# A change to a kernel

A Trainium2 kernel in raw Bass. Each change is traced through the code before it is run; then its result is given, and at the end why.

## The inputs

From the reference program:

~~~python
kernel_name = 'mk_vit_tower_d2_tok_img1024_r4_d8ce14'
~~~

The reference program's inputs, by name, type and shape:

~~~text
x: float32 [16, 3, 96, 96]
L0_tok_W_lin: float32 [256, 768]
L0_tok_b_lin: float32 [256]
L0_tok_class_token: float32 [1, 1, 256]
L0_tok_position_embeddings: float32 [1, 37, 256]
L0_attn_w_q: float32 [256, 1024]
L0_attn_w_k: float32 [256, 1024]
L0_attn_w_v: float32 [256, 1024]
L0_attn_w_o: float32 [1024, 256]
L0_attn_rel_bias_table: float32 [32, 16]
L0_ffn_router_w: float32 [7, 256]
L0_ffn_w_gate: float32 [7, 256, 1024]
L0_ffn_w_up: float32 [7, 256, 1024]
L0_ffn_w_down: float32 [7, 1024, 256]
L0_ffn_sw_gate: float32 [1, 256, 1024]
L0_ffn_sw_up: float32 [1, 256, 1024]
L0_ffn_sw_down: float32 [1, 1024, 256]
L1_attn_W_delta: float32 [256, 256]
L1_attn_b_delta: float32 [256]
L1_attn_W_value: float32 [256, 256]
L1_attn_b_value: float32 [256]
L1_ffn_W_r: float32 [256, 256]
L1_ffn_W_k: float32 [256, 256]
L1_ffn_W_v: float32 [256, 256]
L1_ffn_mu_r: float32 [256]
L1_ffn_mu_k: float32 [256]
~~~

## The kernel

This version passes the check below. Parts that the changes do not touch are left out, as marked.

~~~python
import math
from contextlib import ExitStack
import numpy as np
import concourse.bass as bass
from concourse import mybir
F32 = mybir.dt.float32
F32R = mybir.dt.float32r
ACT = mybir.ActivationFunctionType
ALU = mybir.AluOpType
AX = mybir.AxisListType
P = 128
B = 16
# ... lines 13 to 29 left out
C = 2
NC = N // C
BC = B // C
NPC = BC * NP
PAIRS = B // 2
PPC = PAIRS // C
# ... lines 36 to 57 left out
BACK = KH * C - FRONT
# ... lines 59 to 63 left out
def vit_tower(nc, patches, w_lin, par, const, table, w_q, w_k, w_v, w_o, w_gate, w_up, w_down, w_l1, rconst, out):
    ctx = ExitStack()
    with ctx:
# ... lines 67 to 88 left out
        zero = sb("zeros", P)
# ... lines 90 to 95 left out
        ps = ctx.enter_context(nc.psum_tensor("ps", [P, 8, 512], F32))
        xrows = nc.dram_tensor("expert_rows", (XROWS, D), F32).ap()
        yrows = nc.dram_tensor("expert_out", (ZROW + P, D), F32).ap()
        PW = KF * NPC * C
# ... lines 100 to 141 left out
            return x_h[:, 0:KD * D], x_l[:, 0:KD * D]
        tmp = [vreg[:, o:o + KD * N] for o in [L1W + k * KD * N for k in range(4)] + [0, KD * N]]
        silu_k, prod_k = ptb[:, 2 * NC:4 * NC], sreg[:, 4 * G:4 * G + 2 * NC]
        silu_b, prod_b, wprod_b = (sreg[:, k * 2 * NC:(k + 1) * 2 * NC] for k in range(3))
        route = sreg[:, 1800:3072]
        bias_q = ptb[:, 0:HEADS * T]
        cbe = ptb[:, 0:N]
        ident = cb[:, CB_ID:CB_ID + P]
        XT = [(0, 4, 7, 0), (4, 8, 7, 0), (8, 10, 6, 0)]
        assert XT[-1][1] == TT * KD
        LG0, POS0, CNT0 = 0, 48, 96
        count_i = ctx.enter_context(nc.sbuf_tensor("count_i", [P, 1], mybir.dt.int32))
        row_i = ctx.enter_context(nc.sbuf_tensor("row_i", [P, 3 * TT], mybir.dt.uint32))
        s = {n: sem(n) for n in (
            "d_par d_const d_table d_l1 d_out "
            "const_set pad_set gap_set bias_mm bias_ev d_bias tok_hi tok_lo tok_mm cls_set h_ready "
            "ln_mean ln_xc ln_sq ln_var ln_log ln_rs ln_xn ln_hi ln_lo "
            "v_mm v_ev_act v_ev_dve q_mm k_mm q_ev k_ev sc_mm sc_ev maxed shifted expd summed recip normed "
            "pt_mm pt_ev ctx_mm ctx_hi ctx_lo wo_mm "
            "d_rc d_zero d_zero_y d_rows d_x1 d_x2 xt_mm xt_ok sel_set pos_mm count_set rows_set tokw_set acc_ok acc1_ok "
            "g_mm g_silu g_mul g_hi g_lo xg_mm g_xh g_xl g_y y_ok r_scaled mixed z_ok t_mm "
            "b_mm b_silu b_mul b_hi b_lo b_dn "
            "rt_mm rt_shift rt_exp dve_chain comb_set cb_mm cb_ev "
            "up_lo gu_mm silu_ok gate_mul "
            "weighted cbe_set hid_hi hid_lo dn_mm moe_mm l1_hi l1_lo ra_mm ra_sig "
            "mix_mul mix_ok mix_hi mix_lo mixr_lo rk_mm r_sig k_relu k_sq k_hi k_lo vv_mm gated out_ok out0_ok").split()}
        d_patch = [sem(f"d_patch{i}") for i in range(3)]
        d_w = [sem(f"d_w{i}") for i in range(3)]
        w_hi = [sem(f"w_hi{i}") for i in range(3)]
        w_lo = [sem(f"w_lo{i}") for i in range(3)]
        HALVES = ("g0", "u0", "g1", "u1")
        PARTS = HALVES + ("dn",)
        d_e = {n: sem(f"d_{n}") for n in PARTS}
        hi_e = {n: sem(f"hi_{n}") for n in PARTS}
        lo_e = {n: sem(f"lo_{n}") for n in PARTS}
        d_y = [sem(f"d_y{i}") for i in range(2)]
        d_back = [sem(f"d_back{t}") for t in range(TT)]
        d_late = [sem(f"d_late{t}") for t in range(TT)]
        def bank(k, cols=512, off=0):
            return ps[:, k, off:off + cols]
        def chunk(a, c, width=N):
            return pat(a, c * NC, [width, KD], [1, NC])
        def piece(a, n, rows=KH):
            if n == "dn":
                return a[:, 2 * W1:2 * W1 + rows * D]
            return pat(a[:], (n[0] == "u") * W1 + int(n[1]) * (HID // 2), [HID, KD], [1, HID // 2])
        def tokens(t):
            return min(P, N - t * P)
        def unit(u):
            return (u // KH, u % KH) if u < KH else (1, u - KH + KH * C - FRONT if u < FRONT else u - FRONT)
        def image(half, j, b, a):
            return 8 * half + 4 * j + 2 * b + a
        def tiles8(t):
            return pat(sreg[0:QR, :], (t % 3) * SC, [T2, 8], [1, T])
        def context_of(a, hp, c):
            return pat(a, hp * N + c * NC, [4 * T, 2], [2 * T, 2], [1, 2 * T])
        def context_banks():
            return pat(ps[:, 4, :], 0, [2 * T, 2], [512, 2], [1, 2 * T])
        def v_bank(pair, n):
            return 2 * (pair % 2) + n if pair < PPC else 2 + n
        def qk_bank(n):
            return 4 if n == 1 else 6
        def var_bank(L, c):
            return 6 - 2 * c if L == 1 else 4 + 2 * c
        block = ctx.enter_context(nc.Block())
        @block.sync
        def _(sp):
            for i in range(3):
                for o, x, n in ((wlin_s, w_lin, KF * D // 3), (patch_s, patches, PW // 3)):
                    sp.dma_start(o[:, i * n:(i + 1) * n], x[:, i * n:(i + 1) * n]).then_inc(d_patch[i], 16)
            sp.dma_start(pb[:], par).then_inc(s["d_par"], 16)
            sp.dma_start(cb[:], const).then_inc(s["d_const"], 16)
            sp.dma_start(tb[0:BUCKETS, :], table).then_inc(s["d_table"], 16)
            def part(p):
                return ws[:, p * W1:(p + 1) * W1]
            def rows(w, k):
                return w.rearrange("(k p) n -> p k n", p=P)
            sp.dma_start(part(2).rearrange("p (k n) -> p k n", k=KD), rows(w_v, KD)).then_inc(d_w[2], 16)
            sp.dma_start(part(1).rearrange("p (k n) -> p k n", k=KD), rows(w_k, KD)).then_inc(d_w[1], 16)
            sp.dma_start(part(0).rearrange("p (k n) -> p k n", k=KD), rows(w_q, KD)).then_inc(d_w[0], 16)
            sp.wait_ge(w_lo[2], 1)
            sp.dma_start(part(2).rearrange("p (k n) -> p k n", k=HP), rows(w_o, HP)).then_inc(d_w[2], 16)
            sp.wait_ge(s["bias_ev"], 2)
            sp.wait_ge(s["gap_set"], 1)
            for b2 in range(2):
                sp.dma_start(bias[b2 * RT:b2 * RT + T, :], bias_q[0:T, :]).then_inc(s["d_bias"], 16)
            sp.dma_start(xrows[0:E * SLOTS, :].rearrange("(p r) n -> p (r n)", p=P).rearrange("p (a b) -> p a b", b=P),
                         pat(zero[:], 0, [0, E * SLOTS * D // P // P], [1, P])).then_inc(s["d_zero"], 16)
            sp.dma_start(yrows[YLAST - SLOTS:YLAST, :].rearrange("(p r) n -> p (r n)", p=P).rearrange("p (a b) -> p a b", b=P),
                         pat(zero[:], 0, [0, SLOTS * D // P // P], [1, P])).then_inc(s["d_zero_y"], 16)
            sp.dma_start(yrows[ZROW:ZROW + P, :].rearrange("p (a b) -> p a b", b=P),
                         pat(zero[:], 0, [0, D // P], [1, P])).then_inc(s["d_zero_y"], 16)
            def load(n, e, rows=KH):
                x = e % NX
                if n == "dn":
                    sp.dma_start(piece(ws, n, rows).rearrange("p (k n) -> p k n", k=rows),
                                 w_down[x].rearrange("(k p) n -> p k n", p=P)[:, 0:rows, :]).then_inc(d_e[n], 16)
                else:
                    w, j = (w_gate if n[0] == "g" else w_up), int(n[1])
                    sp.dma_start(piece(ws, n),
                                 w[x].rearrange("(k p) n -> p k n", p=P)[:, :, j * (HID // 2):(j + 1) * (HID // 2)]
                                 ).then_inc(d_e[n], 16)
            def reload(n, e, rows=KH):
                sp.wait_ge(lo_e[n], e)
                load(n, e, rows)
            sp.wait_ge(w_lo[0], 1)
            sp.wait_ge(s["up_lo"], 2)
            load("g0", 0)
            load("g1", 0)
            sp.wait_ge(w_lo[1], 1)
            sp.wait_ge(s["up_lo"], 1)
            load("u0", 0)
            load("u1", 0)
            sp.wait_ge(w_lo[2], 2)
            load("dn", 0)
            for n in HALVES:
                reload(n, 1)
            reload("dn", 1)
            sp.wait_ge(s["d_rows"], 16 * 2 * TT)
            sp.dma_start(x_rows[:, 0:G].rearrange("p (s n) -> p s n", s=ST),
                         xrows[0:SLOTS, :].rearrange("(s p) n -> p s n", p=P)).then_inc(s["d_x1"], 16)
            sp.dma_start(x_rows[:, G:E * G].rearrange("p (s n) -> p s n", n=D),
                         xrows[SLOTS:E * SLOTS, :].rearrange("(s p) n -> p s n", p=P)).then_inc(s["d_x2"], 16)
            for n in HALVES:
                reload(n, 2)
            for e in range(2, E):
                reload("dn", e)
# ... lines 269 to 276 left out
            for c in range(C):
# ... lines 278 to 283 left out
            sp.wait_ge(s["d_out"], 16 * C)
        @block.gpsimd
        def _(pool):
            g = nc.gpsimd
            g.memset(ones[:], 1.0 / D).then_inc(s["const_set"], 1)
            g.memset(zero[:], 0.0).then_inc(s["const_set"], 1)
# ... lines 290 to 363 left out
            with pool.Else():
                def dense_expert(e):
# ... lines 366 to 371 left out
                    def low(u):
                        pool.wait_ge(s["hid_hi"], e * 16 + (u + 1 - BACK))
                        g.tensor_tensor(hid_l[:, (u % 4) * NC:(u % 4 + 1) * NC],
                                        wprod_b[:, (u % 2) * NC:(u % 2 + 1) * NC],
                                        hid_h[:, (u % 4) * NC:(u % 4 + 1) * NC].bitcast(F32),
                                        ALU.subtract).then_inc(s["hid_lo"], 1)
                    weigh(0)
                    for u in range(1, 16):
                        weigh(u)
                        low(u - 1)
                    low(15)
                for i in range(2):
                    g.memset(wprod_b[:, i * NC:(i + 1) * NC], 0.0).then_inc(s["weighted"], 1)
                pool.wait_ge(s["cb_ev"], 2 * E)
                pool.wait_ge(s["weighted"], 2)
                def weighted_expert(e):
                    g.tensor_copy(cbe, cbc[:, bass.ds((e - 1) * N, N)]).then_inc(s["cbe_set"], 1)
                    pool.wait_ge(s["cbe_set"], e)
                    dense_expert(e)
                weighted_expert(1)
                with pool.Fori(2, NX) as e:
                    half_low("u0", e)
                    half_low("u1", e)
                    weighted_expert(e)
                g.memset(small[:, 16:17], 0.0).then_inc(s["xg_mm"], E - 1)
                half_low("u0", NX)
                down_low(NX, KH // 2)
            for c in range(C):
                pool.wait_ge(s["mix_hi"], 2 * c + 2)
                g.tensor_tensor(chunk(xl[:], c), chunk(tmp[2], c), chunk(xh[:], c).bitcast(F32),
                                ALU.subtract).then_inc(s["mixr_lo"], 1)
            pool.wait_ge(s["gated"], 1)
            g.tensor_tensor(chunk(tmp[5], 0), chunk(hT[:], 0), chunk(tmp[2], 0), ALU.add).then_inc(s["out0_ok"], 1)
        @block.scalar
        def _(act):
            a = nc.scalar
            def log_exp_tables():
                a.preload_act_table_set("natural_log_exp_and_others")
            log_exp_tables()
            def w_high(p, n):
                a.activation(wh[:, p * W1:p * W1 + n], ws[:, p * W1:p * W1 + n], ACT.Copy).then_inc(w_hi[p], 1)
            for i in range(3):
                act.wait_ge(d_patch[i], 32)
                for o, x, n in ((wh, wlin_s, KF * D // 3), (patch_h, patch_s, PW // 3)):
                    a.activation(o[:, i * n:(i + 1) * n], x[:, i * n:(i + 1) * n], ACT.Copy).then_inc(s["tok_hi"], 1)
            act.wait_ge(d_w[2], 16)
            w_high(2, W1)
            act.wait_ge(d_w[1], 16)
            w_high(1, W1)
            act.wait_ge(d_w[0], 16)
            act.wait_ge(s["tok_mm"], 4)
            w_high(0, W1)
            def preload(func, j):
                a.activation(small[:, 8 + j:9 + j], eps[:, 0:1], func)
            def square(L, c):
                act.wait_ge(s["ln_xc"], 2 * L + c + 1)
                a.activation(chunk(sq[:], c), chunk(xc[:], c), ACT.Square).then_inc(s["ln_sq"], 1)
            def root(L, c):
                r = rstd[:, c * NC:(c + 1) * NC]
                act.wait_ge(s["ln_var"], 2 * L + c + 1)
                a.activation(r, bank(var_bank(L, c), NC), ACT.Ln, bias=eps[:, 0:1]).then_inc(s["ln_log"], 1)
                act.wait_ge(s["ln_log"], 2 * L + c + 1)
                a.activation(r, r, ACT.Exp, scale=-0.5).then_inc(s["ln_rs"], 1)
            def high(L, c):
                act.wait_ge(s["ln_xn"], 2 * L + c + 1)
# ... lines 437 to 444 stand in the diff
                if L == 2:
                    preload(ACT.Sigmoid, 4)
            act.wait_ge(s["const_set"], 3)
            act.wait_ge(s["pad_set"], 3)
            norm(0)
            def v_evac(pair):
                act.wait_ge(s["v_mm"], 2 * pair + 1)
                a.activation(v_half(pair, 0), ps[0:VR, v_bank(pair, 0), :], ACT.Copy).then_inc(s["v_ev_act"], 1)
            for pair in range(PPC):
                v_evac(pair)
            def q_evac(n):
                hp, c = n // 2, n % 2
                act.wait_ge(s["q_mm"], n + 1)
                if hp >= 2:
                    act.wait_ge(s["sc_mm"], 2 * hp - 2)
                a.activation(qb[:, (hp % 2) * NT + c * NC:(hp % 2) * NT + (c + 1) * NC], bank(qk_bank(n), NC),
                             ACT.Copy).then_inc(s["q_ev"], 1)
            def k_evac(n):
                hp, c = n // 2, n % 2
                act.wait_ge(s["k_mm"], n + 1)
                if hp >= 2:
                    act.wait_ge(s["sc_mm"], 2 * hp - 2)
                a.activation(kb[:, (hp % 2) * N + c * NC:(hp % 2) * N + (c + 1) * NC], bank(qk_bank(n) + 1, NC),
                             ACT.Copy).then_inc(s["k_ev"], 1)
            for n in range(2):
                q_evac(n)
                k_evac(n)
            for t in range(2 * HP + 2):
                if t >= 2:
                    v = t - 2
                    act.wait_ge(s["pt_mm"], v + 1)
                    if v >= 2:
                        act.wait_ge(s["ctx_mm"], v - 1)
                    a.activation(pat(ptb[0:VR, :], (v % 2) * NC, [T, 8], [1, T]),
                                 pat(ps[0:VR, 2, :], 0, [RT, 8], [1, T]), ACT.Copy).then_inc(s["pt_ev"], 1)
                if t + 2 < 2 * HP:
                    q_evac(t + 2)
                    k_evac(t + 2)
                if t == 3:
                    act.wait_ge(d_w[2], 32)
                    w_high(2, W1)
                if t < 2 * HP:
                    act.wait_ge(s["shifted"], t + 1)
                    a.activation(tiles8(t), tiles8(t), ACT.Exp).then_inc(s["expd"], 1)
                if t < 2:
                    v_evac(PPC + 2 * t)
                    v_evac(PPC + 2 * t + 1)
                if t >= 2:
                    act.wait_ge(s["ctx_mm"], v + 1)
                    hp, c = v // 2, v % 2
                    a.activation(context_of(ctx_h, hp, c), context_banks(), ACT.Copy).then_inc(s["ctx_hi"], 1)
            act.dma_start(rcb, rconst).then_inc(s["d_rc"], 16)
            def piece_high(n, e, rows=KH):
                act.wait_ge(d_e[n], e * 16 + 16)
                a.activation(piece(wh, n, rows), piece(ws, n, rows), ACT.Copy).then_inc(hi_e[n], 1)
            piece_high("g0", 0)
            piece_high("g1", 0)
            square(1, 0)
            piece_high("u0", 0)
            piece_high("u1", 0)
            root(1, 0)
# ... lines 506 to 508 left out
            square(1, 1)
            root(1, 1)
# ... lines 511 to 655 left out
            norm(2)
# ... lines 657 to 674 left out
            square(3, 0)
            square(3, 1)
            root(3, 0)
            root(3, 1)
# ... lines 679 to 684 left out
            for c in range(C):
# ... lines 686 to 696 left out
        def _(dve):
# ... lines 698 to 729 left out
            def centre(L, c):
                dve.wait_ge(s["ln_mean"], 2 * L + c + 1)
                v.tensor_tensor(chunk(xc[:], c), chunk(hT[:], c), pat(bank(2 * c), 0, [0, KD], [1, NC]),
                                ALU.subtract).then_inc(s["ln_xc"], 1)
            def normal(L, c):
                dve.wait_ge(s["ln_rs"], 2 * L + c + 1)
                v.tensor_tensor(chunk(xnf[:], c, NT), chunk(xc[:], c), pat(rstd[:], c * NC, [0, KD], [1, NC]),
                                ALU.mult).then_inc(s["ln_xn"], 1)
            def low(L, c):
                dve.wait_ge(s["ln_hi"], 2 * L + c + 1)
                sub(chunk(xl[:], c, NT), chunk(xnf[:], c, NT), chunk(xh[:], c, NT)).then_inc(s["ln_lo"], 1)
            def norm(L):
                centre(L, 0)
                centre(L, 1)
                if L == 0:
                    dve.wait_ge(w_hi[0], 1)
                    w_low(0, W1 // 2)
                for c in range(C):
                    normal(L, c)
                    low(L, c)
                    if L == 0 and c == 0:
                        dve.wait_ge(s["bias_mm"], 1)
                        v.tensor_copy(pat(bias_q[0:T, :], 0, [T, HEADS], [1, 32]),
                                      pat(ps[0:T, 1, :], 0, [1, HEADS], [HEADS, 32])).then_inc(s["bias_ev"], 1)
                        v.tensor_copy(pat(bias_q[0:T, :], 32, [T, HEADS], [1, T - 32]),
                                      pat(ps[0:T, 3, :], 0, [1, HEADS], [HEADS, T - 32])).then_inc(s["bias_ev"], 1)
            norm(0)
# ... lines 757 to 798 left out
                v.tensor_tensor(hT[:, r], hT[:, r], bank(6 - 2 * c + m, NC), ALU.add).then_inc(s["h_ready"], 1)
            add_attention(0)
            add_attention(1)
            centre(1, 0)
# ... lines 803 to 807 left out
            normal(1, 0)
            centre(1, 1)
            low(1, 0)
# ... lines 811 to 815 left out
            normal(1, 1)
# ... lines 817 to 883 left out
            for u in range(FRONT):
# ... lines 885 to 891 left out
                if u == 0:
                    low(1, 1)
# ... lines 894 to 953 left out
                    dve.wait_ge(s["silu_ok"], e * 16 + (u + 1 - BACK))
                    dve.wait_ge(s["weighted"], e * 16 + (u - 15))
                    r = slice((u % 2) * NC, (u % 2 + 1) * NC)
                    v.tensor_tensor(prod_b[:, r], silu_b[:, r], bank(2 * (u % 2) + 1, NC),
                                    ALU.mult).then_inc(s["gate_mul"], 1)
            with dve.If(dve.value_load(count_i[0:1, 0:1]) <= SLOTS):
                def gathered_expert(e):
                    x, final = e - 1, e == E
                    def gate(i):
                        dve.wait_ge(s["g_silu"], x * 4 + (i + 1))
                        v.tensor_tensor(pat(prod_g, (i % 2) * G, [SLOTS, 2], [1, SLOTS]),
                                        pat(silu_g, (i % 2) * G, [SLOTS, 2], [1, SLOTS]),
                                        pat(bank(2 * (i % 2)), SLOTS, [512, 2], [1, SLOTS]),
                                        ALU.mult).then_inc(s["g_mul"], 1)
                    def low(i):
                        dve.wait_ge(s["g_hi"], x * 4 + (i + 1))
                        sub(gh_l[:, i * G:(i + 1) * G], prod_g[:, (i % 2) * G:(i % 2 + 1) * G],
                            gh_h[:, i * G:(i + 1) * G]).then_inc(s["g_lo"], 1)
                    gate(0)
                    low(0)
                    gate(1)
                    low(1)
                    piece_low("g0", e + 1)
                    gate(2)
                    if not final:
                        rows_low(e + 1)
                    low(2)
                    gate(3)
                    low(3)
                    if final:
                        for i in range(4):
                            last_low(i)
                    else:
                        piece_low("g1", e + 1)
                    dve.wait_ge(s["g_y"], e)
                    if e > 2:
                        dve.wait_ge(d_y[e % 2], 16 * ((e - 1) // 2))
                    o = (e % 2) * G + D
                    v.tensor_copy(y_s[:, o:o + D], bank(5, D)).then_inc(s["y_ok"], 1)
                for e in range(1, NX):
                    gathered_expert(e)
                last_low(4)
                for t in range(2):
                    weigh(t)
                back((2, 3, 4))
                dve.wait_ge(s["b_dn"], BACK)
                add_shared(2, s["acc1_ok"])
                add_shared(3, s["acc1_ok"])
                def weigh_late(t):
                    n, o = tokens(t), t * D
                    dve.wait_ge(s["mixed"], t + 1)
                    dve.wait_ge(d_late[t], 16)
                    v.scalar_tensor_tensor(out=back0[0:n, o:o + D], in0=back2[0:n, o:o + D],
                                           scalar=comb[0:n, t * 8 + E - 1:t * 8 + E], in1=back0[0:n, o:o + D],
                                           op0=ALU.mult, op1=ALU.add).then_inc(s["z_ok"], 1)
                def add_routed(m, c):
                    r = slice(m * N + c * NC, m * N + (c + 1) * NC)
                    v.tensor_tensor(hT[:, r], hT[:, r], pat(bank(4 - 2 * m), c * NC, [1, NC]),
                                    ALU.add).then_inc(s["h_ready"], 1)
# ... lines 1013 to 1021 stand in the diff
                dve.wait_ge(s["d_rows"], 16 * 2 * TT)
                dve.wait_ge(s["d_x1"], 16)
                dve.wait_ge(s["d_x2"], 16)
                dve.wait_ge(s["xg_mm"], 1)
                for e in range(E):
                    dve.wait_ge(s["cb_mm"], e + 1)
                    b = 2 * (e % 2)
                    v.tensor_copy(cbc[:, e * N:e * N + 512], bank(b)).then_inc(s["cb_ev"], 1)
                    v.tensor_copy(cbc[:, e * N + 512:(e + 1) * N], bank(b + 1, N - 512)).then_inc(s["cb_ev"], 1)
                dense_expert(1)
                with dve.Fori(2, NX) as e:
                    for n in ("g0", "g1"):
                        piece_low(n, e)
                    dve.wait_ge(hi_e["dn"], e + 1)
                    sub(piece(wl, "dn"), piece(ws, "dn"), piece(wh, "dn")).then_inc(lo_e["dn"], 1)
                    dense_expert(e)
                piece_low("g0", NX)
                dve.wait_ge(s["moe_mm"], KD)
                add_shared(0, s["h_ready"])
                add_shared(1, s["h_ready"])
                back()
                for i in range(5):
                    last_low(i)
# ... lines 1045 to 1052 stand in the diff
                    r = slice(m * N + c * NC, m * N + (c + 1) * NC)
                    dve.wait_ge(s["ra_sig"], i + 1)
                    v.tensor_scalar(tmp[2][:, r], tmp[0][:, r], -1.0, 1.0, ALU.mult, ALU.add)
                    dve.wait_ge(s["ra_mm"], 2 * i + 2)
                    w = v.scalar_tensor_tensor(out=tmp[1][:, r], in0=bank(i, NC),
                                               scalar=pb[:, PB_BV + m:PB_BV + m + 1],
                                               in1=tmp[0][:, r], op0=ALU.add, op1=ALU.mult)
                link(w)
                link(v.memset(pat(tmp[2], c * NC, [N, KD], [T, BC]), 0.0))
                for m in range(KD):
                    r = slice(m * N + c * NC, m * N + (c + 1) * NC)
                    w = v.tensor_tensor_scan(tmp[3][:, r], tmp[2][:, r], tmp[1][:, r], 0.0, ALU.mult, ALU.add)
                link(w)
                for m in range(KD):
                    r = slice(m * N + c * NC, m * N + (c + 1) * NC)
                    v.tensor_tensor(hT[:, r], hT[:, r], tmp[3][:, r], ALU.add).then_inc(s["h_ready"], 1)
            v.memset(pat(xnf[:], 0, [T + 1, KD * B]), 0.0)
            centre(3, 0)
            centre(3, 1)
            def normal_spread(c):
                dve.wait_ge(s["ln_rs"], 7 + c)
                for m in range(KD):
                    v.tensor_tensor(pat(xnf[:], m * XW + c * BC * (T + 1) + 1, [T + 1, BC], [1, T]),
                                    pat(xc[:], m * N + c * NC, [T, BC], [1, T]),
                                    pat(rstd[:], c * NC, [T, BC], [1, T]), ALU.mult).then_inc(s["ln_xn"], 1)
            def mix(c):
                dve.wait_ge(s["ln_xn"], 8 + 2 * c)
                for k in (1, 0):
                    for m in range(KD):
                        j = 2 * k + m
                        dve.wait_ge(s["mix_mul"], 4 * c + 2 * (1 - k) + m + 1)
                        v.scalar_tensor_tensor(out=pat(tmp[2 + k], m * N + c * NC, [T, BC], [1, T]),
                                               in0=pat(xnf[:], m * XW + c * BC * (T + 1) + 1, [T + 1, BC], [1, T]),
                                               scalar=pb[:, PB_MUR + j:PB_MUR + j + 1],
                                               in1=pat(tmp[(4, 1)[k]], m * N + c * NC, [T, BC], [1, T]),
                                               op0=ALU.mult, op1=ALU.add).then_inc(s["mix_ok"], 1)
            def mix_low(c):
                dve.wait_ge(s["mix_hi"], 2 * c + 1)
                dve.wait_ge(s["mix_ok"], 4 * c + 2)
                sub(chunk(xk_l, c), chunk(tmp[3], c), chunk(xk_h, c)).then_inc(s["mix_lo"], 1)
            normal_spread(0)
            mix(0)
            normal_spread(1)
            mix_low(0)
            mix(1)
            mix_low(1)
            for c in range(C):
                dve.wait_ge(s["k_relu"], c + 1)
                v.tensor_tensor(chunk(tmp[4], c), chunk(tmp[1], c), chunk(tmp[1], c), ALU.mult).then_inc(s["k_sq"], 1)
                dve.wait_ge(s["k_sq"], c + 1)
                dve.wait_ge(s["k_hi"], c + 1)
                sub(chunk(xk_l, c), chunk(tmp[4], c), chunk(xk_h, c)).then_inc(s["k_lo"], 1)
            dve.wait_ge(s["r_sig"], KD)
            dve.wait_ge(s["vv_mm"], KD)
            v.tensor_tensor(chunk(tmp[2], 0), chunk(tmp[0], 0), pat(bank(4), 0, [512, KD], [1, NC]),
                            ALU.mult).then_inc(s["gated"], 1)
            for m in range(KD):
                i = KD + m
                r = slice(m * N + NC, m * N + 2 * NC)
                dve.wait_ge(s["r_sig"], i + 1)
                dve.wait_ge(s["vv_mm"], i + 1)
                link(v.tensor_tensor(tmp[2][:, r], tmp[0][:, r], bank(4 + i, NC), ALU.mult))
                v.tensor_tensor(tmp[5][:, r], hT[:, r], tmp[2][:, r], ALU.add).then_inc(s["out_ok"], 1)
        @block.tensor
        def _(pe):
            mm = nc.tensor.matmul
            def three(o, a_h, a_l, b_h, b_l, start, stop):
# ... lines 1120 to 1128 stand in the diff
                pe.wait_ge(s["tok_lo"], 2 * (k // 2) + 2)
                for i, (m, c) in enumerate(MC):
                    w_ = slice(k * D + m * P, k * D + (m + 1) * P)
                    x_ = slice(k * NP * B + c * NPC, k * NP * B + (c + 1) * NPC)
                    w = three(bank(4 + i, NPC), wh[:, w_], wl[:, w_], patch_h[:, x_], patch_l[:, x_],
                              k == 0, k == KF - 1)
                    if k == KF - 1:
                        w.then_inc(s["tok_mm"], 1)
            def mean(L, c):
                pe.wait_ge(s["h_ready"], 4 * L + 2 * c + 2)
                for k in range(KD):
                    w = mm(bank(2 * c, NC), ones[:], hT[:, k * N + c * NC:k * N + (c + 1) * NC],
                           start=(k == 0), stop=(k == KD - 1))
                w.then_inc(s["ln_mean"], 1)
            def variance(L, c):
                pe.wait_ge(s["ln_sq"], 2 * L + c + 1)
                for k in range(KD):
                    w = mm(bank(var_bank(L, c), NC), ones[:], sq[:, k * N + c * NC:k * N + (c + 1) * NC],
                           start=(k == 0), stop=(k == KD - 1))
                w.then_inc(s["ln_var"], 1)
            def norm(L):
                mean(L, 0)
                mean(L, 1)
                variance(L, 0)
                variance(L, 1)
            pe.wait_ge(s["cls_set"], 1)
            norm(0)
            pe.wait_ge(s["d_const"], 16)
            pe.wait_ge(s["d_table"], 16)
            for k in range(T):
                lhs = cb[0:BUCKETS, CB_OH + T - 1 - k:CB_OH + 2 * T - 1 - k]
                w = mm(ps[0:T, 1 + 2 * (k // 32), (k % 32) * HEADS:(k % 32 + 1) * HEADS], lhs, tb[0:BUCKETS, :],
                       start=True, stop=True)
            w.then_inc(s["bias_mm"], 1)
            pe.wait_ge(w_lo[2], 1)
            def value(pair, n):
                if pair == 0 and n == 1:
                    pe.wait_ge(s["bias_ev"], 2)
                held = 2 if pair < PPC else 1
                if pair not in (0, 1):
                    pe.wait_ge(s["v_ev_act"] if n == 0 else s["v_ev_dve"], pair - held + 1)
                i = pair // 2 * 4 + pair % 2
                for k in range(KD):
                    x_h, x_l = (x[:, k * NT + i * T:k * NT + i * T + VR] for x in (xh, xl))
                    w_ = slice(2 * W1 + k * INNER + n * 512, 2 * W1 + k * INNER + (n + 1) * 512)
                    w = three(ps[0:VR, v_bank(pair, n), :], x_h, x_l, wh[:, w_], wl[:, w_], k == 0, k == KD - 1)
                w.then_inc(s["v_mm"], 1)
            pe.wait_ge(s["ln_lo"], 1)
            for pair in range(PPC):
                for n in range(2):
                    value(pair, n)
            pe.wait_ge(s["ln_lo"], 2)
            def project(hp, c, j):
                n = 2 * hp + c
                if n >= 2:
                    pe.wait_ge(s["q_ev"] if j == 0 else s["k_ev"], n)
                for k in range(KD):
                    w_ = slice(j * W1 + k * INNER + hp * P, j * W1 + k * INNER + (hp + 1) * P)
                    x_ = slice(k * NT + c * NC, k * NT + (c + 1) * NC)
# ... lines 1188 to 1192 left out
            for c in range(C):
# ... lines 1194 to 1205 left out
            for t in range(2 * HP + 2):
                if t < 2 * HP:
# ... lines 1208 to 1212 left out
                    for jb in range(4):
                        for a_, hd in ((0, 0), (0, 1), (1, 0), (1, 1)):
                            i = image(half, jb // 2, jb % 2, a_)
                            r = slice(64 * hd, 64 * hd + 64)
                            w = mm(ps[RT * a_:RT * a_ + T, hd, jb * T:(jb + 1) * T],
# ... lines 1218 to 1247 left out
                if t >= 2:
# ... lines 1249 to 1252 left out
                    for j, a_ in ((0, 0), (0, 1), (1, 0), (1, 1)):
                        vo = (4 * half + 2 * j + a_) * INNER + hp * P
                        for b, hd in ((0, 0), (0, 1), (1, 0), (1, 1)):
                            po = (u % 2) * NC + (2 * hd + j) * T2 + a_ * T
                            k_ = slice(RT * b, RT * b + T + b * (T2 - RT))
                            w = mm(ps[64 * hd:64 * hd + 64, 4 + b, (2 * j + a_) * T:(2 * j + a_ + 1) * T],
# ... lines 1259 to 1269 left out
            variance(1, 0)
            output(1, 1, HP // 2, HP)
            mean(1, 1)
            variance(1, 1)
# ... lines 1274 to 1295 left out
            def logits():
                pe.wait_ge(s["ln_lo"], 4)
                for t in range(TT):
                    for k in range(KD):
                        w = mm(bank(6, E, LG0 + t * 8), xnf[:, k * NT + t * P:k * NT + (t + 1) * P],
# ... lines 1301 to 1313 left out
            def positions():
                pe.wait_ge(s["sel_set"], 2)
                for t in range(TT + 1):
                    o = bank(6, 8, POS0 + t * 8) if t < TT else bank(6, 8, CNT0)
                    for j in range(min(t + 1, TT)):
                        w = mm(o, tri_r if j == t else one_r, sel_r[:, j * 8:(j + 1) * 8],
# ... lines 1320 to 1395 left out
                down(e, 15)
            pe.wait_ge(s["count_set"], 1)
            with pe.If(pe.value_load(count_i[0:1, 0:1]) <= SLOTS):
                def gathered_expert(e):
                    x = e - 1
                    x_h, x_l = xg(e)
                    def gate_up(i):
                        if e == 1 and i == 0:
                            pe.wait_ge(s["gate_mul"], FRONT)
                        if x * 4 + i >= 2:
                            pe.wait_ge(s["g_mul"], x * 4 + i - 1)
                        for jj in range(2):
                            j = 2 * i + jj
                            for q in range(2):
                                for k in range(KD):
                                    w_ = slice(q * W1 + k * HID + j * P, q * W1 + k * HID + (j + 1) * P)
                                    x_ = slice(k * SLOTS, (k + 1) * SLOTS)
                                    w = three(ps[:, 2 * (i % 2) + jj, q * SLOTS:(q + 1) * SLOTS], wh[:, w_], wl[:, w_],
                                              x_h[:, x_], x_l[:, x_], k == 0, k == KD - 1)
                        w.then_inc(s["g_mm"], 1)
                    def down(i):
                        pe.wait_ge(s["g_lo"], x * 4 + (i + 1))
                        for j in (2 * i, 2 * i + 1):
                            w_ = slice(2 * W1 + j * D, 2 * W1 + (j + 1) * D)
                            for st in range(ST):
                                h_ = slice(j * SLOTS + st * P, j * SLOTS + (st + 1) * P)
                                w = three(bank(4 + st, D), gh_h[:, h_], gh_l[:, h_], wh[:, w_], wl[:, w_],
                                          j == 0, j == KH - 1)
                        return w
                    half_ready(0, e)
                    pe.wait_ge(s["g_xh"], e)
                    pe.wait_ge(s["g_xl"], e)
                    gate_up(0)
                    gate_up(1)
                    if e == 1:
                        pe.wait_ge(s["acc_ok"], 2)
                    else:
                        pe.wait_ge(s["y_ok"], 2 * x)
                    if e < E:
                        turn_rows(e + 1)
                    half_ready(1, e)
                    gate_up(2)
                    gate_up(3)
                    pe.wait_ge(lo_e["dn"], e + 1)
                    if e < E:
                        pe.wait_ge(s["g_xl"], e + 1)
                    for i in range(3):
                        down(i)
                    down(3).then_inc(s["g_y"], 1)
                def turn_back(t):
                    n = tokens(t)
                    pe.wait_ge(s["z_ok"], t + 1)
                    for m in range(KD):
                        w = nc.tensor.transpose(bank(4 - 2 * m + t // 4, n, (t % 4) * P),
                                                back0[0:n, t * D + m * P:t * D + (m + 1) * P], ident[0:n, 0:n])
                    w.then_inc(s["t_mm"], 1)
                for e in range(1, NX):
                    gathered_expert(e)
                half_ready(0, NX)
                pe.wait_ge(s["g_mul"], 4 * E)
# ... lines 1456 to 1466 stand in the diff
                pe.wait_ge(s["comb_set"], 2)
                pe.wait_ge(s["g_xl"], 1)
                for i in range(KD):
                    mm(bank(4 + i, NC), zero[:], xnf[:, 0:NC], start=True, stop=False)
                for e in range(E):
                    if e >= 2:
                        pe.wait_ge(s["cb_ev"], 2 * (e - 1))
                    for t in range(TT):
                        w = mm(ps[:, 2 * (e % 2) + t // 4, (t % 4) * P:(t % 4 + 1) * P],
                               pat(comb, t * 8 + e, [0, P]), ident, start=True, stop=True)
                    w.then_inc(s["cb_mm"], 1)
                pe.wait_ge(s["cb_ev"], 2 * E)
                with pe.Fori(1, NX) as e:
                    dense_expert(e)
                for i in range(KD):
                    mm(bank(4 + i, P), zero[:], ident, start=False, stop=True).then_inc(s["moe_mm"], 1)
                half_ready(0, NX)
# ... lines 1484 to 1491 stand in the diff
                return [x[:, k * D + m * P:k * D + (m + 1) * P] for x in last_part(w)]
            pe.wait_ge(s["l1_lo"], 5)
            for i, (m, c) in enumerate(MC):
                pe.wait_ge(s["ln_lo"], 5 + c)
                for w_i, b in ((0, 4 + i), (1, i)):
                    for k in range(KD):
                        x_ = slice(k * NT + c * NC, k * NT + (c + 1) * NC)
                        w = three(bank(b, NC), *last(w_i, k, m),
                                  xh[:, x_], xl[:, x_], k == 0, k == KD - 1)
                    w.then_inc(s["ra_mm"], 1)
            norm(3)
            keep_clock(26)
            for c in range(C):
                for w_i, a_h, a_l in ((3, xk_h, xk_l), (2, xh, xl)):
                    pe.wait_ge(s["mix_lo"] if w_i == 3 else s["mixr_lo"], c + 1)
                    for m in range(KD):
                        b = KD * c + m + (4 if w_i == 2 else 0)
                        for k in range(KD):
                            x_ = slice(k * N + c * NC, k * N + (c + 1) * NC)
                            w = three(bank(b, NC), *last(w_i, k, m),
                                      a_h[:, x_], a_l[:, x_], k == 0, k == KD - 1)
                        w.then_inc(s["rk_mm"], 1)
            for i, (m, c) in enumerate(MC):
                pe.wait_ge(s["r_sig"], i + 1)
                pe.wait_ge(s["k_lo"], c + 1)
                for k in range(KD):
                    x_ = slice(k * N + c * NC, k * N + (c + 1) * NC)
                    w = three(bank(4 + i, NC), *last(4, k, m),
                              xk_h[:, x_], xk_l[:, x_], k == 0, k == KD - 1)
                w.then_inc(s["vv_mm"], 1)
def bucket_onehot():
    rp = 36 - np.arange(100)
    half, exact = BUCKETS // 2, BUCKETS // 4
    a = np.abs(rp)
    far = exact + (np.log(np.maximum(a, 1).astype(np.float32) / np.float32(exact))
                   / np.float32(math.log(128 / exact)) * np.float32(half - exact)).astype(np.int32)
    bucket = (rp > 0) * half + np.where(a < exact, a, np.minimum(far, half - 1))
    oh = np.zeros((P, 100), np.float32)
    for j in range(73):
        oh[bucket[j], j] = 1.0
    return oh
def routing_constants():
    p, f = np.arange(P), np.float32
    return np.concatenate([
        (p[:, None] < p[None, :]).astype(f),
        np.ones((P, P), f),
        (p[:, None] + P * np.arange(TT)[None, :] < N).astype(f),
        np.tile(SLOTS * np.arange(E), (P, TT)).astype(f)], axis=1)
def kernel(**inputs):
    import concourse.bacc as bacc
    from concourse.bass_utils import run_bass_kernel_spmd
    x = {k: np.asarray(v) for k, v in inputs.items()}
    def tiles(a):
        return np.ascontiguousarray(a.reshape(-1, P, a.shape[-1]).transpose(1, 0, 2).reshape(P, -1))
    im = x["x"].reshape(B, 3, GRID, PATCH, GRID, PATCH).transpose(1, 3, 5, 0, 2, 4).reshape(FP, B * NP)
    cols = np.concatenate([x["L0_tok_position_embeddings"][0].T, x["L0_tok_class_token"][0].T], axis=1)
    per = [tiles(cols[:, :T]), tiles(cols[:, T:])]
    for n in ("L0_tok_b_lin", "L1_attn_b_delta", "L1_attn_b_value", "L1_ffn_mu_r", "L1_ffn_mu_k"):
        per.append(tiles(x[n][:, None]))
    per.append(tiles(x["L0_ffn_router_w"].T))
# ... lines 1552 to 1576 left out
~~~

## The check

Each version is built for the chip and then run in the instruction-level simulator with its race detector on. The run must end, and the outputs must be finite and agree with the reference within bounds. A version can fail by a data race, a semaphore race, a deadlock, NaN or inf, wrong values, a read of memory that it has not written, or a refusal by the build. The simulator fills memory that was never written with NaN and refuses most reads of bytes that still belong to an earlier tile.

## Change 1, to the kernel above

~~~diff
--- before.py
+++ after.py
@@ -437,8 +437,12 @@
                 a.activation(chunk(xh[:], c, NT), chunk(xnf[:], c, NT), ACT.Copy).then_inc(s["ln_hi"], 1)
             def norm(L):
                 square(L, 0)
-                square(L, 1)
-                root(L, 0)
+                if L == 2:
+                    root(L, 0)
+                    square(L, 1)
+                else:
+                    square(L, 1)
+                    root(L, 0)
                 root(L, 1)
                 high(L, 0)
                 high(L, 1)
@@ -1013,9 +1017,10 @@
                 for c, t0, t1 in ((0, 0, 3), (1, 3, TT)):
                     for t in range(t0, t1):
                         weigh_late(t)
-                    dve.wait_ge(s["t_mm"], t1)
                     if c == 1:
                         dve.wait_ge(s["acc1_ok"], 2)
+                        centre(2, 0)
+                    dve.wait_ge(s["t_mm"], t1)
                     for m in range(KD):
                         add_routed(m, c)
             with dve.Else():
@@ -1045,8 +1050,12 @@
                 dve.wait_ge(s["b_dn"], BACK)
                 add_shared(2, s["h_ready"])
                 add_shared(3, s["h_ready"])
+                centre(2, 0)
             link(v.tensor_scalar(small[:, 4:8], pb[:, PB_MUR:PB_MUR + 4], -1.0, 1.0, ALU.mult, ALU.add))
-            norm(2)
+            centre(2, 1)
+            for c in range(C):
+                normal(2, c)
+                low(2, c)
             for c in range(C):
                 for m in range(KD):
                     i = KD * c + m
@@ -1120,9 +1129,9 @@
                 mm(o, a_h, b_h, start=start, stop=False)
                 mm(o, a_h, b_l, start=False, stop=False)
                 return mm(o, a_l, b_h, start=False, stop=stop)
-            def keep_clock(n):
+            def keep_clock(n, b=3):
                 for _ in range(n):
-                    mm(bank(3, P), zero[:], zero[:], start=True, stop=True)
+                    mm(bank(b, P), zero[:], zero[:], start=True, stop=True)
             pe.wait_ge(s["const_set"], 3)
             keep_clock(15)
             for k in range(KF):
@@ -1456,11 +1465,14 @@
                 back()
                 pe.wait_ge(s["y_ok"], 2 * E)
                 pe.wait_ge(s["b_mul"], BACK)
+                keep_clock(12, 1)
                 for t in range(3):
                     turn_back(t)
+                keep_clock(6, 1)
                 mean(2, 0)
                 for t in range(3, TT):
                     turn_back(t)
+                keep_clock(6, 1)
             with pe.Else():
                 pe.wait_ge(s["gate_mul"], FRONT)
                 pe.wait_ge(s["acc_ok"], 2)
@@ -1484,8 +1496,8 @@
                 pe.wait_ge(s["gate_mul"], NX * 16 - BACK)
                 back()
                 mean(2, 0)
+            variance(2, 0)
             mean(2, 1)
-            variance(2, 0)
             variance(2, 1)
             keep_clock(8)
             def last(w, k, m):
~~~

### Trace

1. The diff, hunk by hunk.
 - ACT `norm(L)`: for L = 2 the order becomes square 0, root 0, square 1, root 1 (`ln_sq`, `ln_var`, `rstd`).
 - DVE, gathered branch: for c = 1, `centre(2, 0)` is inserted after the `acc1_ok` wait, and the `t_mm` wait moves behind it (bank 0, `hT`, `xc`, `ln_xc`).
 - DVE, dense branch: `centre(2, 0)` is added at its end.
 - DVE, common: `norm(2)` becomes `centre(2, 1)`, then normal and low for each c.
 - PE `keep_clock` gains a bank argument, default 3.
 - PE, gathered branch: three `keep_clock(.., 1)` calls write bank 1, columns 0 to 127.
 - PE, common: `variance(2, 0)` moves ahead of `mean(2, 1)`.

2. ACT order. Does `root(2, 0)` before `square(2, 1)` close a cycle? `root(2, 0)` waits `ln_var` >= 5. `variance(2, 0)` on PE waits `ln_sq` >= 5, given by `square(2, 0)`, which waits `ln_xc` >= 5 from `centre(2, 0)`. None of these needs `square(2, 1)`. Counts stay in c order: `ln_sq` 5 then 6, `ln_var` 5 then 6. No cycle arises here.

3. The gathered handshake. `add_routed(0, 0)` and `add_routed(1, 0)` raise `h_ready` from 8 to 10. `mean(2, 0)` waits 4*2+0+2 = 10, writes bank 0 and raises `ln_mean` to 5. DVE meanwhile runs `weigh_late` for t = 3 and 4, raising `z_ok` to 5, before `centre(2, 0)` waits `ln_mean` >= 5. PE therefore gets `z_ok` for `turn_back(3)` and `turn_back(4)` without needing `centre`. `acc1_ok` reaches 2 from the earlier `add_shared` calls. There is no deadlock.

4. Data of `centre(2, 0)`. It reads the c = 0 columns of `hT`. Those were written by `add_routed(m, 0)`, and `ln_mean` >= 5 follows `h_ready` >= 10, so the writes have completed. The later `add_routed(m, 1)` touches the c = 1 columns only. `xc` is declared in omitted lines, so aliasing with `back0` cannot be judged.

5. Warm-up matmuls in bank 1. Who else holds bank 1? Gathered `gate_up` uses banks 0 to 3, read by ACT and by `gate`. PE has already waited `s["g_mul"], 4 * E`, and `b_mul` >= BACK covers the readers of the back units as far as printed. `turn_back` writes banks 4 - 2m + t // 4, that is 4, 5, 2 and 3, and `mean(2, 0)` writes bank 0. The operands `zero[:]` are set under `const_set`. With `start=True` the has_written bits of bank 1 are cleared, and no printed group is open there. This place is clean on printed lines.

6. `variance(2, 0)` moved. `var_bank(2, 0)` = 4 + 0 = 4. The write is `mm(bank(4, NC), ...)`, gated only by `pe.wait_ge(s["ln_sq"], 5)`. What held bank 4 before? `mean(2, 1)` came first, waiting `h_ready` >= 4*2+2+2 = 12, hence every `add_routed`. Does anything replace that wait?

7. Readers of bank 4. `add_routed(m, c)` reads `pat(bank(4 - 2 * m), c * NC, [1, NC])`. For m = 0 and c = 1 that is bank 4 from column NC on. The code splits token tiles as `(0, 0, 3), (1, 3, TT)`, with TT = 5 by the five `last_low` and `XT` tiles. T = 37 (36 patch positions and a class token) and B = 16 give N = 592, NC = 296. So c = 1 reads columns 296 to 511 of bank 4 and then bank 5. These columns hold the results of `turn_back(2)` and `turn_back(3)` in bank 4.

8. Ordering of the pair. On DVE the sequence is now `centre(2, 0)`, wait `t_mm` >= 5, `add_routed(0, 1)`, `add_routed(1, 1)`. On the other path `centre(2, 0)` raises `ln_xc` to 5, ACT runs `square(2, 0)`, `ln_sq` becomes 5, and PE starts `variance(2, 0)` in bank 4. The signal leaves DVE before `add_routed(0, 1)` is issued, and PE waits for nothing from that read. The `h_ready` >= 12 wait stands behind `variance(2, 0)`. The two accesses are unordered.

9. Does disjointness close it? The bytes differ: variance writes columns 0 to 295, the read takes 296 to 511. The first matmul with `start=True` clears bits and not data, so values survive by this route. But the Trainium skill's PSUM page says the hazard goes by bank and 32-partition quadrant, not by address: a TensorE write with a VectorE read of disjoint columns of one bank raises PSUM_COLLISION. Both accesses span 128 partitions, so all four quadrants coincide.

10. Does timing separate them in practice? `square(2, 0)` covers 592 elements and takes a while, and `add_routed(0, 1)` covers 296, so the read usually ends first if `t_mm` is already 5. That depends on timing: `t_mm` comes after `turn_back(4)` and DVE could be late. No semaphore makes it certain. The kernel elsewhere avoids such sharing: `var_bank` gives L = 1 the swapped order, and `turn_back(3)` into bank 4 stands behind `mean(2, 0)`, which waits for the c = 0 reads.

11. Remaining places. In the dense branch `centre(2, 0)` follows all `add_shared` calls on DVE, whose queue the skill gives as strict FIFO, so `variance(2, 0)` there comes after those reads. `mean(2, 1)` writes bank 2, read by `add_routed(1, 1)`, behind `h_ready` >= 12. `variance(2, 1)` writes bank 6 after it. `normal(2, c)` and `low(2, c)` keep their old waits. These hold.

12. Forecast. The only fault met in the printed lines is the bank 4 pair: PE's `variance(2, 0)` write against DVE's `add_routed(0, 1)` read, unordered since the `h_ready` >= 12 wait fell behind. No deadlock or count error stands ahead of it. Because the bytes are disjoint and typical timing separates them, a detector working by bytes or by actual overlap could let it pass. The expected first failure is a data race as a PSUM bank conflict.

Verdict before the run: it fails with a data race (chance of passing: 36 in 100).

### Result

The version failed with a data race.

~~~text
PsumBankConflict: PSUM bank conflict (core 0): PE WRITE(ps) and the earlier DVE READ(ps) both use PSUM bank 4, partitions 0-31, and nothing orders them: the earlier instruction is DVE instruction #296 and engine PE is only synchronized with DVE instructions through #295.
Prior Instruction I-2284 : DVE TensorTensor wait:S[t_mm]>=5 out=[dt.float32@hT_set+296:[[1184, 128], [1, 296]]] in=[dt.float32@hT_set+296:[[1184, 128], [1, 296]], dt.float32@ps_set+2344:[[4096, 128], [1, 296]]] op=AluOpType.add  update:S[h_ready]++1
Current Instruction I-6006 :  PE Matmult wait:S[ln_sq]>=5 out=[dt.float32@ps_set+2048:[[4096, 128], [1, 296]]] in=[dt.float32@x_squared_set:[[1184, 128], [1, 296]], dt.float32@ones_over_d_set:[[128, 128], [1, 128]]] start_tensor_calc=True stop_tensor_calc=False tile_size=(128, 128) tile_position=(0, 0) 
~~~

## Why change 1 failed

Another version passed the same check. Against the failing version:

~~~diff
--- before.py
+++ after.py
@@ -202,7 +202,7 @@
         def qk_bank(n):
             return 4 if n == 1 else 6
         def var_bank(L, c):
-            return 6 - 2 * c if L == 1 else 4 + 2 * c
+            return 6 - 2 * c if L == 1 else 2 * c if L == 2 else 4 + 2 * c
         block = ctx.enter_context(nc.Block())
         @block.sync
         def _(sp):
~~~

In the gathered branch DVE runs `centre(2, 0)`, then `dve.wait_ge(s["t_mm"], t1)` and `add_routed(0, 1)`. That add reads `pat(bank(4), NC, ...)`: offset 2048 + 296 = 2344, the message's `ps_set+2344`, I-2284 (DVE #296).

`centre(2, 0)` raises `ln_xc` to 5, ACT's `square(2, 0)` raises `ln_sq` to 5, and PE starts `variance(2, 0)` (I-6006) in `var_bank(2, 0)` = 4, offset 2048. PE is thus synchronised with DVE only through #295. The `h_ready` >= 12 wait in `mean(2, 1)`, which covers all four `add_routed` calls, now stands behind it.

In the passing kernel `mean(2, 1)` preceded `variance(2, 0)`, and `centre(2, 0)` followed every `add_routed`; either ordered the pair.

The repair sends L = 2 to banks 0 and 2. Bank 0's reader, `centre(2, 0)`, precedes `ln_sq` 5; `variance(2, 1)` in bank 2 follows `mean(2, 1)`, whose `h_ready` wait covers `add_routed(1, 1)`, and its own wait for `ln_sq` >= 6 comes after `centre(2, 1)`, the reader of that mean. This cures the pair.

The deciding rule is the message's, by bank and partitions, and the PSUM page agrees: a TensorE write and a VectorE read of one bank and quadrant, disjoint columns included, raise `PSUM_COLLISION` when they overlap, and the read mostly returns wrong data. So on a chip the run can end with that error and wrong values whenever timing overlaps the two; this was not run on one.

The trace in hindsight. Steps 6 to 9 decided it: the moved wait, bank 4 as the shared bank, and the hazard by bank and quadrant rather than by byte. Recounted: N = 592, NC = 296, offset 2344, and `h_ready` 10 then 12 all agree with the code and the message. One reason in step 7 is wrong, though its value is right: the five `last_low` calls do not count token tiles, since `pe.wait_ge(s["l1_lo"], 5)` and `last(w_i, k, m)` with w_i from 0 to 4 tie them to the five last weight matrices. TT = 5 follows from `XT[-1][1] == TT * KD` with KD = 2, and the message's `t_mm` >= 5 agrees.

Step 12's doubt, that a detector by bytes or actual overlap "could let it pass", is settled: the check reported disjoint columns as a bank conflict. Step 10's timing estimate was not run and did not matter to the check. Step 4 on aliasing of `xc` and step 5 on the earlier readers of bank 1 rested on left-out lines. The trace named no second fault.

To carry over. When a PSUM write on PE is moved ahead of an instruction whose wait covered a DVE read, list every reader of that bank, whatever its columns, and check that the write's remaining wait is signalled after each of them.
